# A change to a kernel

A Trainium2 kernel in raw Bass. Each change is traced through the code before it is run; then its result is given, and at the end why.

## The inputs

The reference program's inputs, by name, type and shape:

~~~text
L0_attn_a_u: float32 [2, 512, 256]
L0_attn_a_W_in: float32 [1288, 256]
L0_attn_a_conv_w: float32 [768, 1, 4]
L0_attn_a_conv_b: float32 [768]
L0_attn_a_dt_bias: float32 [8]
L0_attn_a_A_log: float32 [8]
L0_attn_a_D: float32 [8]
L0_attn_a_norm_w: float32 [512]
L0_attn_a_W_out: float32 [256, 512]
L0_attn_b_Wq: float32 [256, 256]
L0_attn_b_bq: float32 [256]
L0_attn_b_Wk: float32 [256, 256]
L0_attn_b_bk: float32 [256]
L0_attn_b_Wv: float32 [256, 256]
L0_attn_b_bv: float32 [256]
L0_attn_b_Wo: float32 [256, 256]
L0_attn_b_bo: float32 [256]
L0_attn_b_pk: float32 [1, 4, 256]
L0_attn_b_pv: float32 [1, 4, 256]
L0_ffn_Wr: float32 [256, 8]
L0_ffn_br: float32 [8]
L0_ffn_W1: float32 [256, 1024]
L0_ffn_b1: float32 [1024]
L0_ffn_W2: float32 [1024, 256]
L0_ffn_b2: float32 [256]
L0_ffn_A1: float32 [8, 16, 256]
L0_ffn_B1: float32 [8, 1024, 16]
L0_ffn_A2: float32 [8, 16, 1024]
L0_ffn_B2: float32 [8, 256, 16]
~~~

## The kernel

This version passes the check below. Parts that the changes do not touch are left out, as marked.

~~~python
import math
from contextlib import ExitStack
import concourse.bass as bass
from concourse import mybir
P = 128
BATCH, SEQ, DM = 2, 512, 256
TPB = SEQ // P
NT = BATCH * TPB
KD = DM // P
EPS = 1e-5
DI, DS, NH, HD, DCONV = 512, 128, 8, 64, 4
CD = DI + 2 * DS
# ... lines 13 to 15 left out
AH, AD, PRE, TOPK = 16, 16, 4, 64
SLOT = 32
QT = AH * SLOT // P
KT = AH * AD // P
HPT = P // SLOT
# ... lines 21 to 27 stand in the diff
SHIFT = 2.0
DIAG = P + PRE
NE, RK, FF = 8, 16, 1024
# ... lines 31 to 43 left out
R_DTB, R_AL, R_D, R_BR, R_B2, R_BV, R_BO = 0, 8, 16, 24, 32, 288, 544
# ... lines 45 to 48 left out
    def sb(name, shape, dt=F32):
        return ctx.enter_context(nc.sbuf_tensor(name, shape, dt))
    T = Tiles()
    T.x = sb("x", [P, NT, DM])
    T.xn = sb("xn", [P, NT, DM])
    T.xnT = sb("xnT", [P, BATCH, KD, SEQ])
    T.ln_st = sb("ln_st", [P, NT, 6])
    T.ln_mv = sb("ln_mv", [P, NT, 2])
    T.ln_ve = sb("ln_ve", [P, NT])
    T.ln_r = sb("ln_r", [P, NT])
    T.cols = sb("cols", [P, NCOL])
    T.rows = sb("rows", [P, NROW])
    T.wq = sb("wq", [P, KD, AH * SLOT])
    T.wk = sb("wk", [P, KD, DM])
    T.wv = sb("wv", [P, KD, DM])
    T.wo = sb("wo", [P, KD, DM])
    T.pre_k = sb("pre_k", [P, KT, PRE])
    T.w_ra = sb("w_ra", [P, KD, NE + P])
    T.w1 = sb("w1", [P, KD, FF])
    T.b1l = sb("b1l", [P, FF])
    T.w2a = sb("w2a", [P, FT, DM + P])
    T.b2l = sb("b2l", [P, DM])
    T.ident = sb("ident", [P, P])
    T.ones = sb("ones", [P, P])
    T.upto = sb("upto", [P, P])
    T.after = sb("after", [P, P])
    T.half = sb("half", [P, NT])
    T.iota16 = sb("iota16", [P, DEPTH])
    T.iota8 = T.iota16[:, 0:NE]
    T.minus1 = sb("minus1", [P, GH])
    T.blocks = sb("blocks", [P, P])
    T.tab = sb("tab", [P, TPB, 4])
    T.ident_b = sb("ident_b", [P, P], BF16)
    T.mask_b = sb("mask_b", [P, DIAG], BF16)
    T.ps = ctx.enter_context(nc.psum_tensor("ps", [P, 8, 512], F32))
    return T
def start_up(nc, T, d):
    with ExitStack() as ctx:
# ... lines 87 to 110 left out
        with nc.Block() as block:
            @block.sync
            def _(sp):
                for dst, src in loads:
                    sp.dma_start(dst, src).then_inc(s_load, 16)
                for dst, src in later_loads:
                    sp.dma_start(dst, src).then_inc(T.s_later, 16)
                sp.wait_ge(s_load, 16 * len(loads))
            @block.gpsimd
            def _(pool):
# ... lines 121 to 161 left out
        def sem(name):
            return ctx.enter_context(nc.semaphore(f"{tag}_{name}"))
        self.T = T
# ... lines 165 to 172 left out
        T, lo, hi = self.T, b * TPB, (b + 1) * TPB
# ... lines 174 to 185 left out
        T, lo, hi = self.T, b * TPB, (b + 1) * TPB
# ... lines 187 to 189 left out
        T = self.T
# ... lines 191 to 197 left out
        T = self.T
# ... lines 199 to 202 left out
        def sb(name, shape, dt=F32):
            return ctx.enter_context(nc.sbuf_tensor("m_" + name, shape, dt))
        def sem(name):
            return ctx.enter_context(nc.semaphore("m_" + name))
        ps = T.ps
# ... lines 208 to 212 left out
        v, rl, na, u, s1, s2, s3, s4, dts, a, dw, _ = [sm[:, i, :] for i in range(12)]
# ... lines 214 to 257 left out
        s_y = sem("y")
# ... lines 259 to 448 left out
            def link(ins):
                done[0] += 1
                ins.then_inc(s_dve, 1)
                dve.wait_ge(s_dve, done[0])
# ... lines 453 to 549 left out
def ffn(nc, T, tag, out=None):
    with ExitStack() as ctx:
        def sb(name, shape, dt=F32):
            return ctx.enter_context(nc.sbuf_tensor(f"{tag}_{name}", shape, dt))
        def sem(name):
            return ctx.enter_context(nc.semaphore(f"{tag}_{name}"))
        ps = T.ps
        lg = sb("lg", [P, NT, NE])
        top = sb("top", [P, NT, NE])
        idx = sb("idx", [P, NT, NE], U32)
        idf = sb("idf", [P, NT, NE])
        neg = sb("neg", [P, NT])
# ... lines 562 to 583 left out
        s_neg = sem("neg")
# ... lines 585 to 588 left out
        s_h0 = sem("h0")
# ... lines 590 to 593 left out
        s_wide = sem("wide")
        s_wTp = sem("wTp")
        s_wT = sem("wT")
        s_rank = sem("rank")
# ... lines 598 to 603 left out
        RT, HB, DN, TP, RK_ACC = (0, 1, 2, 3), (6, 7, 2, 3), (6, 7), 4, (0, 1)
# ... lines 605 to 731 left out
        def _(dve):
            done = [0]
            def link(ins):
                done[0] += 1
                ins.then_inc(s_dve, 1)
                dve.wait_ge(s_dve, done[0])
            def route(b):
                own = slice(b * TPB, (b + 1) * TPB)
# ... lines 740 to 766 left out
            for b in range(BATCH):
# ... lines 768 to 793 left out
                for f in range(FT):
# ... lines 795 to 802 left out
                    dve.tensor_tensor(mixT[:, f, :], part[:, i % 2, 0, :], part[:, i % 2, 1, :],
                                      ALU.add).then_inc(s_mix, 1)
                dve.wait_ge(s_rank, 2 * (b + 1))
# ... lines 806 to 810 left out
                dve.tensor_tensor(t2T[:, :], part[:, 0, 0, :], part[:, 0, 1, :], ALU.add).then_inc(s_t2T, 1)
                dve.wait_ge(s_t2T, b + 1)
                for t in range(TPB):
# ... lines 814 to 817 left out
                    dve.tensor_tensor(T.x[:, g, :], ps[:, DN[t % 2], 0:DM], xa[:, t, :], ALU.add).then_inc(s_x, 1)
            dve.wait_ge(s_x, NT)
        @block.sync
        def _(sp):
            if out is not None:
                for g in range(NT):
                    b, t = divmod(g, TPB)
                    sp.wait_ge(s_x, g + 1)
                    sp.dma_start(out[b, t * P:(t + 1) * P, :], T.x[:, g, :]).then_inc(s_out, 16)
                sp.wait_ge(s_out, 16 * NT)
def attention(nc, T):
    with ExitStack() as ctx:
        def sb(name, shape, dt=F32):
            return ctx.enter_context(nc.sbuf_tensor("a_" + name, shape, dt))
        def sem(name):
            return ctx.enter_context(nc.semaphore("a_" + name))
        ps = T.ps
        WMAX = SEQ + PRE
        ROUNDS = TOPK // 8
        VW = SLOT
# ... lines 838 to 845 stand in the diff
        mom1 = sb("mom1", [P, TPB, AH])
        mom2 = sb("mom2", [P, TPB, AH])
        sd = sb("sd", [P, TPB, AH])
        tmp = sb("tmp", [P, TPB, AH])
        shift = sb("shift", [P, TPB, AH])
        thr0 = sb("thr0", [P, TPB, AH])
        gain = sb("gain", [P, TPB, AH])
        y = sb("y", [P, YR, GH, WMAX])
# ... lines 854 to 862 stand in the diff
        c2 = sb("c2", [P, 2, GH])
        w = sb("w", [P, 8, GH])
        off0 = sb("off0", [P, 2, GH])
        move = sb("move", [P, 2, GH])
        thr1 = sb("thr1", [P, 2, GH])
        thr2 = sb("thr2", [P, 2, GH])
        below = sb("below", [P, GH, WMAX])
        m16 = sb("m16", [P, 2, GH, DEPTH])
# ... lines 871 to 873 left out
        thr = sb("thr", [P, 2, 2, GH])
        bad = sb("bad", [P, 2, GH + 1])
# ... lines 876 to 883 stand in the diff
        o = sb("o", [P, TPB, DM])
        oT = qT[:, :, 0:DM].rearrange("p t (k c) -> p t k c", k=KD)
        xa = qT[:, :, DM:2 * DM]
# ... lines 887 to 889 left out
        s_qkT = sem("qkT")
        s_v = sem("v")
        s_vs = sem("vs")
        s_one = sem("one")
# ... lines 894 to 902 left out
        s_sd = sem("sd")
# ... lines 904 to 910 stand in the diff
        s_thr1 = sem("thr1")
        s_thr2 = sem("thr2")
# ... lines 913 to 924 stand in the diff
        s_vt = sem("vt")
        s_pv = sem("pv")
# ... lines 927 to 933 left out
        s_gen = sem("gen")
        s_ht = sem("ht")
        s_low = sem("low")
        block = ctx.enter_context(nc.Block())
        QB, VB = (2, 3, 4, 5), (6, 7)
        KTB, GB, QTB, QGB = (2, 3), (4, 5), (2, 3), ((6, 7), (0, 1))
        SC, TB, HT, OB = (2, 4), (6, 7), 1, 0
        FB, FO = (2, 3, 4, 5), (6, 7)
        GPT = AH // GH
# ... lines 943 to 953 stand in the diff
            return (place_of(g)[1] + 1) * P + PRE
        def banks(g, u):
            if width(g) <= SEQ:
# ... lines 957 to 963 stand in the diff
        def _(pe):
            def project(b):
# ... lines 966 to 968 left out
                for i in range(KT + QT):
                    wt, m = (T.wk, i) if i < KT else (T.wq, i - KT)
                    if i >= 4:
                        pe.wait_ge(s_qkT, b * (KT + QT) + i - 3)
# ... lines 973 to 976 left out
                for t in range(TPB):
                    if t >= 2:
                        pe.wait_ge(s_vs, b * TPB + t - 1)
# ... lines 980 to 983 left out
                pe.wait_ge(s_qkT, (b + 1) * (KT + QT))
            def moments(b):
# ... lines 986 to 1002 left out
                pe.wait_ge(s_vs, (b + 1) * TPB)
                for t in range(TPB):
# ... lines 1005 to 1014 left out
                    for m in range(QT):
                        q = qT[:, m, t * P:(t + 1) * P]
                        pe.matmul(ps[:, QGB[t % 2][0], m * P:(m + 1) * P], q, gram[:, m % KT, :], start=True, stop=True)
                        last = pe.matmul(ps[:, QGB[t % 2][1], m * HPT:(m + 1) * HPT], q, k_sum[:, m % KT, :],
# ... lines 1019 to 1070 stand in the diff
                if g:
                    pe.wait_ge(s_on, g)
                pe.transpose(ps[:, OB, 0:P], ohT[:, :], T.ident[:, :]).then_inc(s_back, 1)
            def turn_tokens(n):
                t = n % TPB
                pe.wait_ge(s_on, (n // TPB + 1) * GPB)
# ... lines 1077 to 1088 left out
            for b in range(BATCH):
                project(b)
# ... lines 1091 to 1111 stand in the diff
                    finish(n)
                pe.wait_ge(s_x, (b + 1) * TPB)
        @block.scalar
        def _(act):
            act.activation(bqs[:, :], T.cols[:, C_BQ:C_BQ + QT], ACT.Copy, scale=AD ** -0.5).then_inc(s_bqs, 1)
            act.wait_ge(s_bqs, 1)
            def project(b):
                norm.scalar(act, b)
                for i in range(KT + QT):
                    m = i if i < KT else i - KT
                    act.wait_ge(s_qk, b * (KT + QT) + i + 1)
                    if i >= KT:
                        ins = act.activation(qT[:, m, :], ps[:, QB[i % 4], :], ACT.Identity, bias=bqs[:, m:m + 1],
                                             scale=AD ** -0.5)
                    else:
# ... lines 1127 to 1135 stand in the diff
                for t in range(TPB):
                    act.wait_ge(s_qt, b * TPB + t + 1)
                    if t >= 2:
                        act.wait_ge(s_mom, b * TPB + t - 1)
                    act.activation(q_tok[:, t % 2, :], ps[:, QTB[t % 2], :], ACT.Copy).then_inc(s_qtok, 1)
                act.wait_ge(s_var, b + 1)
                act.activation(tmp[:, :, :], sd[:, :, :], ACT.Sqrt).then_inc(s_sd, 1)
            def count(g, n, bias, out, done, used):
                if g >= 2:
                    act.wait_ge(used, g - 1)
                if g:
                    act.wait_ge(done, g * GH)
                for u in range(GH):
# ... lines 1149 to 1174 stand in the diff
                    act.wait_ge(s_back, g)
                act.activation(ohT[:, :], ps[:, HT, 0:P], ACT.Copy).then_inc(s_ohT, 1)
            def turn_out(n):
                act.wait_ge(s_oTp, n + 1)
                act.activation(oT[:, n % TPB, :, :], ps[:, FB[n % TPB], 0:DM].rearrange("p (k t) -> p k t", k=KD),
# ... lines 1180 to 1203 stand in the diff
        def _(pool):
            done = [0]
            def link(ins):
                done[0] += 1
# ... lines 1208 to 1217 stand in the diff
                    pool.wait_ge(s_y, b * GPB * GH)
                    pool.wait_ge(s_c0, b * GPB * GH)
                link(pool.tensor_tensor(tmp[:, :, :], mom1[:, :, :], mom1[:, :, :], ALU.mult))
                link(pool.tensor_tensor(sd[:, :, :], mom2[:, :, :], tmp[:, :, :], ALU.subtract))
                pool.tensor_scalar(sd[:, :, :], sd[:, :, :], 1e-20, None, ALU.max).then_inc(s_var, 1)
                pool.wait_ge(s_sd, b + 1)
                pool.tensor_scalar(thr0[:, :, :], tmp[:, :, :], SHIFT, None, ALU.mult)
                pool.tensor_tensor(gain[:, :, :], tmp[:, :, :], T.tab[:, :, 1:2].to_broadcast([P, TPB, AH]), ALU.mult)
                link(pool.tensor_tensor(sd[:, :, :], tmp[:, :, :], T.tab[:, :, 0:1].to_broadcast([P, TPB, AH]),
# ... lines 1227 to 1239 stand in the diff
                off1, diff, square, far, rise, least, over, step = (w[:, i, :] for i in range(8))
                link(pool.tensor_scalar(off1, c1[:, q, :], float(2 * AIM - width(g)), None, ALU.add))
                pool.tensor_tensor(diff, off1, off0[:, q, :], ALU.subtract)
# ... lines 1243 to 1250 left out
                link(pool.tensor_tensor(step, step, over, ALU.mult))
                if g >= 2:
# ... lines 1253 to 1258 stand in the diff
                if t * P + 1 + PRE <= TOPK:
                    pool.tensor_scalar(thr[:, q, 0, :], thr[:, q, 0, :], T.tab[:, t, 2:3], T.tab[:, t, 3:4], ALU.mult,
# ... lines 1261 to 1286 stand in the diff
            def signal(ins):
                done[0] += 1
                ins.then_inc(s_dve, 1)
            def link(ins):
                signal(ins)
                dve.wait_ge(s_dve, done[0])
            def moments(b):
# ... lines 1294 to 1301 left out
                for t in range(TPB):
# ... lines 1303 to 1309 left out
                    link(dve.scalar_tensor_tensor(prod[:, :], ps[:, QGB[t % 2][0], :], 1.0 / SEQ, q_tok[:, t % 2, :],
                                                  ALU.mult, ALU.mult))
# ... lines 1312 to 1350 stand in the diff
                if stage == 0:
                    dve.wait_ge(s_m16, (g + 1) * GH)
                    dve.wait_ge(s_c2, (g + 1) * GH)
                    ins = dve.tensor_tensor(place[:, :, :], rank[:, t, :].unsqueeze(1).to_broadcast(shape),
                                            c2[:, q, :].unsqueeze(2).to_broadcast(shape), ALU.is_equal)
                    signal(ins)
                dve.wait_ge(s_dve, done[0])
                if stage == 1:
                    for n in range(2):
                        ins = dve.tensor_tensor(picked[:, n, :, :], place[:, :, :], m16[:, q, :, n:n + DEPTH - 1],
                                                ALU.mult)
# ... lines 1362 to 1368 stand in the diff
                    dve.scalar_tensor_tensor(bad[:, q, 0:GH], thr[:, q, 1, :], 0.0, thr[:, q, 0, :], ALU.max, ALU.is_ge,
                                             accum_out=bad[:, q, GH:GH + 1]).then_inc(s_rank, 1)
            def general(g, u):
                wd = width(g)
                yu = y[:, g % YR, u, 0:wd]
                dve.max(m8[:, 0, :], yu).then_inc(s_gen, 1)
                n = 1
                for r in range(ROUNDS):
                    dve.wait_ge(s_gen, n)
                    dve.match_replace(left[:, 0:wd], m8[:, r, :], yu if r == 0 else left[:, 0:wd],
                                      SENT).then_inc(s_gen, 1)
                    n += 1
                    dve.wait_ge(s_gen, n)
# ... lines 1382 to 1419 stand in the diff
                dve.tensor_tensor(T.x[:, n, :], ps[:, FO[n % 2], 0:DM], xa[:, n % TPB, :], ALU.add).then_inc(s_x, 1)
# ... lines 1421 to 1474 stand in the diff
        T = place(nc, ctx)
        T.s_later = ctx.enter_context(nc.semaphore("s_later"))
        with nc.sbuf_tensor("w_in", [P, KD, IN_PROJ], F32) as w_in, nc.sbuf_tensor("w_out", [P, ET, DM], F32) as w_out:
# ... lines 1478 to 1482 left out
        attention(nc, T)
# ... lines 1484 to 1494 stand in the diff
        lo, hi = -8.0, 8.0
        for _ in range(60):
            mid = 0.5 * (lo + hi)
            if 0.5 * (1.0 + math.erf(mid / math.sqrt(2.0))) < share:
                lo = mid
# ... lines 1500 to 1521 left out
        for odd in range(2):
# ... lines 1523 to 1557 left out
~~~

## The check

Each version is built for the chip and then run in the instruction-level simulator with its race detector on. The run must end, and the outputs must be finite and agree with the reference within bounds. A version can fail by a data race, a semaphore race, a deadlock, NaN or inf, wrong values, a read of memory that it has not written, or a refusal by the build. The simulator fills memory that was never written with NaN and refuses most reads of bytes that still belong to an earlier tile. The race detector takes semaphore waits and drains, with what follows from them, as order. Queue order serves between TensorE's matmuls and transposes, except in the row-tile case below; on another engine it does not order a compute instruction's write after an earlier compute instruction's read, whatever the distance. It also counts as data races, when nothing orders them, two engines on one PSUM bank and 32-partition quadrant, reads included; two matmuls from different row tiles of one tiling mode into one bank and quadrant; and two Pool instructions in which different Q7 cores both read or both write the same 16 partitions, the cores being counted from each operand's start partition. A wait on an engine's compute instruction covers its earlier compute instructions. Most reads of SBUF or PSUM bytes last written under another tensor's name are refused, padding included.

## Change 1, to the kernel above

~~~diff
--- before.py
+++ after.py
@@ -21,7 +21,7 @@
 SENT = -3.0e38
 NEG = -1.0e30
 GH = 4
-YR, ER, NR = 5, 3, 4
+YR, ER = 5, 4
 DEPTH = 16
 AIM = TOPK - DEPTH // 2
 FAR = (DEPTH - 1.5) ** 2
@@ -838,8 +838,8 @@
         TAIL = GH * PRE
         qT = sb("qT", [P, QT, SEQ])
         kT = sb("kT", [P, KT, WMAX])
-        v = sb("v", [P, TPB, AH, VW])
-        v_tail = sb("v_tail", [TAIL, TPB, AH, VW])
+        v = sb("v", [P, TPB, KT, 2, HPT, VW])
+        v_tail = sb("v_tail", [TAIL, TPB, KT, 2, HPT, VW])
         bqs = sb("bqs", [P, QT])
         gram = sb("gram", [P, KT, P])
         k_sum = sb("k_sum", [P, KT, HPT])
@@ -854,9 +854,13 @@
         k_tok = y[:, 0, :, 0:DM]
         q_tok = y[:, 1, 0:2, 0:SEQ]
         prod = y[:, 1, 2, 0:SEQ]
-        E = sb("E", [P, ER, GH, WMAX])
+        mb = sb("mb", [P, 2, GH, WMAX], BF16)
         ymax = sb("ymax", [P, YR, GH])
-        nmax = sb("nmax", [P, NR, GH])
+        nh = sb("nh", [P, 2, GH], BF16)
+        nl = sb("nl", [P, 2, GH, PRE], BF16)
+        mt = sb("mt", [P, 2, GH, PRE], BF16)
+        nmax = sb("nmax", [P, 2, GH])
+        k_end = sb("k_end", [P, KT, TPB, GH, PRE])
         junk = sb("junk", [P, 3, GH, WMAX], BF16)
         c0 = sb("c0", [P, 2, GH])
         c1 = sb("c1", [P, 2, GH])
@@ -876,8 +880,7 @@
         flags = sb("flags", [P, 2, GH + 1])
         left = sb("left", [P, WMAX])
         m8 = sb("m8", [P, ROUNDS, 8])
-        prT = sb("prT", [P, 2, SEQ])
-        tail = sb("tail", [P, 2, TAIL])
+        prT = sb("prT", [P, ER, SEQ])
         tailT = sb("tailT", [TAIL, P])
         ohT = sb("ohT", [P, P])
         rinv = sb("rinv", [P, 2, GH])
@@ -904,7 +907,7 @@
         s_thr0 = sem("thr0")
         s_sc = sem("sc")
         s_y = sem("y")
-        s_nmax = sem("nmax")
+        s_neg = sem("neg")
         s_c0 = sem("c0")
         s_c1 = sem("c1")
         s_c2 = sem("c2")
@@ -913,12 +916,12 @@
         s_m16 = sem("m16")
         s_rank = sem("rank")
         s_flag = sem("flag")
-        s_E = sem("E")
-        s_sel = sem("sel")
-        s_tp = sem("tp")
+        s_mb = sem("mb")
+        s_mt = sem("mt")
+        s_st = sem("st")
+        s_kend = sem("kend")
         s_pT = sem("pT")
-        s_tail = sem("tail")
-        s_tt = sem("tt")
+        s_tl = sem("tl")
         s_tailT = sem("tailT")
         s_ohT = sem("ohT")
         s_back = sem("back")
@@ -943,11 +946,15 @@
         GPB = TPB * GPT
         LAG = 4
         def place_of(g):
-            half, j = divmod(g % GPB, GPB // 2)
-            return g // GPB, ((1, 2), (3, 0))[half][j % 2], j // 2 * GH
-        def tile_of(h):
-            odd, half, slot = h % 2, h // 2 // HPT, h // 2 % HPT
-            return odd * KT + half, half, SLOT * slot
+            sizes, j = divmod(g % GPB, GPB // 2)
+            odd, half = divmod(j // 2, KT)
+            return g // GPB, ((1, 2), (3, 0))[sizes][j % 2], odd, half
+        def own_heads(ap, g):
+            _, _, odd, half = place_of(g)
+            return ap.rearrange("p (half slot odd) -> p half slot odd", half=KT, odd=2)[:, half, :, odd]
+        def head_of(g, u):
+            _, _, odd, half = place_of(g)
+            return half * 2 * HPT + 2 * u + odd
         def by_head(ap):
             return ap.rearrange("p (half slot odd) -> p odd half slot", half=KT, odd=2)
         def width(g):
@@ -957,7 +964,7 @@
                 return ps[:, SC[0] + u, :]
             return ps[:, SC[u % 2]:SC[u % 2] + 2, :].rearrange("p a c -> p (a c)")
         def steps(b):
-            return range(b * GPB - 1, (b + 1) * GPB + LAG)
+            return range(b * GPB - 1, (b + 1) * GPB + LAG + 1)
         def mine(b, g):
             return b * GPB <= g < (b + 1) * GPB
         @block.tensor
@@ -1019,52 +1026,77 @@
                                          start=True, stop=True)
                     last.then_inc(s_qg, 1)
                 pe.wait_ge(s_mom, (b + 1) * TPB)
-                pe.wait_ge(s_one, 4)
+                pe.wait_ge(s_one, 5)
                 pe.wait_ge(s_vt, 16 * (b + 1) * (GH + 1))
-            def scores(g, u):
-                b, t, h0 = place_of(g)
-                h = h0 + u
-                if width(g) > SEQ and u >= 2:
-                    pe.wait_ge(s_y, g * GH + u - 1)
+                pe.wait_ge(s_kend, (b + 1) * 2 * HPT)
+            def scores(g, us):
+                b, t, odd, half = place_of(g)
+                mq, lo, top = odd * KT + half, t * P, min(width(g), SEQ)
+                if width(g) > SEQ and us[0] >= 2:
+                    pe.wait_ge(s_y, g * GH + us[0])
                 elif g:
                     pe.wait_ge(s_y, g * GH)
-                mq, m, r = tile_of(h)
-                q = qT[r:r + SLOT, mq, t * P:(t + 1) * P]
-                out = banks(g, u)
-                lo, top = t * P, min(width(g), SEQ)
-                pe.matmul(out[:, 0:top], q, kT[r:r + SLOT, m, 0:top], start=True, stop=False, skip_group_check=True)
-                last = pe.matmul(out[:, lo:top], T.ident_b[:, :], T.mask_b[:, 0:top - lo], start=False, stop=True,
-                                 skip_group_check=True)
-                if width(g) > SEQ:
-                    pe.matmul(out[:, SEQ:WMAX], q, kT[r:r + SLOT, m, SEQ:WMAX], start=True, stop=False,
-                              skip_group_check=True)
-                    last = pe.matmul(out[:, SEQ:WMAX], T.ident_b[:, :], T.mask_b[:, P:DIAG], start=False, stop=True,
-                                     skip_group_check=True)
-                last.then_inc(s_sc, 1)
-            def turn_tails(g):
-                pe.wait_ge(s_tail, g + 1)
+                for u in us:
+                    own = slice(u * SLOT, (u + 1) * SLOT)
+                    pe.matmul(banks(g, u)[:, 0:top], qT[own, mq, t * P:(t + 1) * P], kT[own, half, 0:top], start=True,
+                              stop=False, skip_group_check=True)
+                for u in us:
+                    own = slice(u * SLOT, (u + 1) * SLOT)
+                    if width(g) > SEQ:
+                        pe.matmul(banks(g, u)[:, SEQ:WMAX], qT[own, mq, t * P:(t + 1) * P], kT[own, half, SEQ:WMAX],
+                                  start=True, stop=False, skip_group_check=True)
+                for u in us:
+                    last = pe.matmul(banks(g, u)[:, lo:top], T.ident_b[:, :], T.mask_b[:, 0:top - lo], start=False,
+                                     stop=True, skip_group_check=True)
+                    if width(g) > SEQ:
+                        last = pe.matmul(banks(g, u)[:, SEQ:WMAX], T.ident_b[:, :], T.mask_b[:, P:DIAG], start=False,
+                                         stop=True, skip_group_check=True)
+                    last.then_inc(s_sc, 1)
+            def across_tail(g):
+                b, t, odd, half = place_of(g)
+                mq, q, out = odd * KT + half, g % 2, ps[0:TAIL, HT, P:2 * P]
+                pe.wait_ge(s_mt, g + 1)
+                pe.wait_ge(s_neg, g + 1)
                 if g:
                     pe.wait_ge(s_ohT, g)
-                pe.transpose(ps[0:TAIL, HT, P:2 * P], tail[:, g % 2, :], T.ident[:, :]).then_inc(s_tt, 1)
-            def turn(g, u):
-                t, i = place_of(g)[1], g * GH + u
+                pe.matmul(out, k_end[:, half, t, :, :].rearrange("p u c -> p (u c)"), qT[:, mq, t * P:(t + 1) * P],
+                          start=True, stop=False, skip_group_check=True)
+                pe.matmul(out, mt[:, q, :, :].rearrange("p u c -> p (u c)"), T.ident_b[:, :], start=False, stop=False,
+                          skip_group_check=True)
+                pe.matmul(out, nl[:, q, :, :].rearrange("p u c -> p (u c)"), T.ident_b[:, :], start=False, stop=True,
+                          skip_group_check=True).then_inc(s_tl, 1)
+            def across(g, us):
+                b, t, odd, half = place_of(g)
+                mq, q, wide = odd * KT + half, g % 2, (t + 1) * P
+                i = g * GH + us[0]
                 if i >= 2:
-                    pe.wait_ge(s_pT, i - 1)
+                    pe.wait_ge(s_pT, i)
                 for j in range(t + 1):
-                    last = pe.transpose(ps[:, TB[i % 2], j * P:(j + 1) * P], E[:, g % ER, u, j * P:(j + 1) * P],
-                                        T.ident[:, :])
-                last.then_inc(s_tp, 1)
-            def values(g, u):
-                b, t, h0 = place_of(g)
-                i = g * GH + u
-                pe.wait_ge(s_pT, i + 1)
+                    for u in us:
+                        own = slice(u * SLOT, (u + 1) * SLOT)
+                        pe.matmul(ps[:, TB[u % 2], j * P:(j + 1) * P], kT[own, half, j * P:(j + 1) * P],
+                                  qT[own, mq, t * P:(t + 1) * P], start=(j == 0), stop=False, skip_group_check=True)
+                for u in us:
+                    out = ps[:, TB[u % 2], 0:wide]
+                    for j in range(t + 1):
+                        pe.matmul(out[:, j * P:(j + 1) * P], mb[:, q, u, j * P:(j + 1) * P], T.ident_b[:, :],
+                                  start=False, stop=False, skip_group_check=True)
+                    every = T.ident_b[:, :].unsqueeze(1).to_broadcast([P, t + 1, P])
+                    pe.matmul(out, nh[:, q, u:u + 1].to_broadcast([P, P]), every, start=False, stop=False,
+                              skip_group_check=True)
+                    pe.matmul(out, nl[:, q, u, 0:1].to_broadcast([P, P]), every, start=False, stop=True,
+                              skip_group_check=True).then_inc(s_st, 1)
+            def values(g, us):
+                b, t, odd, half = place_of(g)
+                pe.wait_ge(s_pT, g * GH + us[-1] + 1)
                 for j in range(t + 1):
-                    last = pe.matmul(ps[u * SLOT:(u + 1) * SLOT, HT, 0:P], v[:, j, h0 + u, :],
-                                     prT[:, i % 2, j * P:(j + 1) * P], start=(j == 0), stop=False,
-                                     skip_group_check=True)
+                    for u in us:
+                        last = pe.matmul(ps[u * SLOT:(u + 1) * SLOT, HT, 0:P], v[:, j, half, odd, u, :],
+                                         prT[:, u, j * P:(j + 1) * P], start=(j == 0), stop=False,
+                                         skip_group_check=True)
                 last.then_inc(s_pv, 1)
-                if u == GH - 1:
-                    pe.matmul(ps[:, HT, 0:P], v_tail[:, t, h0:h0 + GH, :].rearrange("p h c -> p (h c)"), tailT[:, :],
+                if us[-1] == GH - 1:
+                    pe.matmul(ps[:, HT, 0:P], v_tail[:, t, half, odd, :, :].rearrange("p u c -> p (u c)"), tailT[:, :],
                               start=False, stop=True, skip_group_check=True).then_inc(s_ht, 1)
             def turn_back(g):
                 pe.wait_ge(s_ohT, g + 1)
@@ -1091,21 +1123,19 @@
                 moments(b)
                 for k in steps(b):
                     first = (GH if width(k + 1) <= SEQ else 2) if mine(b, k + 1) else 0
-                    for u in range(first):
-                        scores(k + 1, u)
+                    if first:
+                        scores(k + 1, range(first))
+                    if mine(b, k - LAG - 1):
+                        turn_back(k - LAG - 1)
                     if mine(b, k - LAG):
-                        g = k - LAG
-                        turn_tails(g)
-                        turn(g, 0)
-                        for u in range(GH):
-                            if u + 1 < GH:
-                                turn(g, u + 1)
-                            values(g, u)
-                    if mine(b, k + 1):
-                        for u in range(first, GH):
-                            scores(k + 1, u)
+                        across_tail(k - LAG)
+                        across(k - LAG, (0, 1))
+                    if first == 2:
+                        scores(k + 1, (2, 3))
                     if mine(b, k - LAG):
-                        turn_back(k - LAG)
+                        across(k - LAG, (2, 3))
+                        values(k - LAG, (0, 1))
+                        values(k - LAG, (2, 3))
                 for n in range(b * TPB, (b + 1) * TPB):
                     turn_tokens(n)
                 for n in range(b * TPB, (b + 1) * TPB):
@@ -1127,9 +1157,19 @@
                         ins = act.activation(kT[:, m, 0:SEQ], ps[:, QB[i % 4], :], ACT.Identity,
                                              bias=T.cols[:, C_BK + m:C_BK + m + 1])
                     ins.then_inc(s_qkT, 1)
+            def key_ends(b):
+                act.wait_ge(s_one, 5)
+                act.wait_ge(s_qkT, b * (KT + QT) + KT)
+                if b:
+                    act.wait_ge(s_ht, b * GPB)
+                for u in range(HPT):
+                    own = slice(u * SLOT, (u + 1) * SLOT)
+                    act.activation(k_end[own, :, 0:TPB - 1, u, :], kT[own, :, P:SEQ].rearrange(
+                        "p m (t c) -> p m t c", c=P)[:, :, :, 0:PRE], ACT.Copy).then_inc(s_kend, 1)
+                    act.activation(k_end[own, :, TPB - 1, u, :], kT[own, :, SEQ:WMAX], ACT.Copy).then_inc(s_kend, 1)
             def moments(b):
                 if b:
-                    act.wait_ge(s_sel, b * GPB * GH)
+                    act.wait_ge(s_mb, b * GPB * GH)
                 for j in range(TPB):
                     act.wait_ge(s_kt, b * TPB + j + 1)
                     act.activation(k_tok[:, j, :], ps[:, KTB[j % 2], 0:DM], ACT.Copy).then_inc(s_ktok, 1)
@@ -1149,26 +1189,20 @@
                     if done is s_c0:
                         act.wait_ge(s_y, g * GH + u + 1)
                     act.activation(junk[:, n, u, 0:width(g)], y[:, g % YR, u, 0:width(g)], ACT.Sign,
-                                   bias=bias[:, u:u + 1], scale=-1.0,
+                                   bias=bias(u), scale=-1.0,
                                    accum_out=out[:, g % 2, u:u + 1]).then_inc(done, 1)
             def exponents(g):
-                act.wait_ge(s_nmax, g + 1)
-                if g >= ER:
-                    act.wait_ge(s_tp, (g - ER + 1) * GH)
+                t = place_of(g)[1]
+                act.wait_ge(s_tl, g + 1)
+                if g:
+                    act.wait_ge(s_ht, g)
+                act.activation(tailT[:, :], ps[0:TAIL, HT, P:2 * P], ACT.Exp).then_inc(s_tailT, 1)
                 for u in range(GH):
-                    act.activation(E[:, g % ER, u, 0:width(g)], y[:, g % YR, u, 0:width(g)], ACT.Exp,
-                                   bias=nmax[:, g % NR, u:u + 1]).then_inc(s_E, 1)
-            def turn(g):
-                t = place_of(g)[1]
-                act.wait_ge(s_tt, g + 1)
-                act.activation(tailT[:, :], ps[0:TAIL, HT, P:2 * P], ACT.Copy).then_inc(s_tailT, 1)
-                for u in range(GH):
-                    i = g * GH + u
-                    act.wait_ge(s_tp, i + 1)
-                    if i >= 2:
-                        act.wait_ge(s_pv, i - 1)
-                    act.activation(prT[:, i % 2, 0:(t + 1) * P], ps[:, TB[i % 2], 0:(t + 1) * P],
-                                   ACT.Copy).then_inc(s_pT, 1)
+                    act.wait_ge(s_st, g * GH + u + 1)
+                    if g:
+                        act.wait_ge(s_pv, 2 * (g - 1) + 1 + u // 2)
+                    act.activation(prT[:, u, 0:(t + 1) * P], ps[:, TB[u % 2], 0:(t + 1) * P],
+                                   ACT.Exp).then_inc(s_pT, 1)
             def take_heads(g):
                 act.wait_ge(s_ht, g + 1)
                 if g:
@@ -1180,24 +1214,23 @@
                                ACT.Copy).then_inc(s_oT, 1)
             for b in range(BATCH):
                 project(b)
+                key_ends(b)
                 moments(b)
                 act.wait_ge(s_thr0, b + 1)
                 for k in steps(b):
+                    if mine(b, k - LAG - 1):
+                        take_heads(k - LAG - 1)
+                    if mine(b, k - 1):
+                        act.wait_ge(s_thr1, k)
+                        count(k - 1, 1, lambda u: thr1[:, (k - 1) % 2, u:u + 1], c1, s_c1, s_thr2)
+                    if mine(b, k):
+                        t = place_of(k)[1]
+                        count(k, 0, lambda u: thr0[:, t, head_of(k, u):head_of(k, u) + 1], c0, s_c0, s_thr1)
+                    if mine(b, k - LAG):
+                        exponents(k - LAG)
                     if mine(b, k - 2):
                         act.wait_ge(s_thr2, k - 1)
-                        count(k - 2, 2, thr2[:, k % 2, :], c2, s_c2, s_rank)
-                    if mine(b, k):
-                        _, t, h0 = place_of(k)
-                        count(k, 0, thr0[:, t, h0:h0 + GH], c0, s_c0, s_thr1)
-                    if mine(b, k - 1):
-                        act.wait_ge(s_thr1, k)
-                        count(k - 1, 1, thr1[:, (k - 1) % 2, :], c1, s_c1, s_thr2)
-                    if mine(b, k - 2):
-                        exponents(k - 2)
-                    if mine(b, k - LAG):
-                        turn(k - LAG)
-                    if mine(b, k - LAG):
-                        take_heads(k - LAG)
+                        count(k - 2, 2, lambda u: thr2[:, k % 2, u:u + 1], c2, s_c2, s_rank)
                 for n in range(b * TPB, (b + 1) * TPB):
                     turn_out(n)
         @block.gpsimd
@@ -1208,10 +1241,11 @@
                 ins.then_inc(s_pool, 1)
                 pool.wait_ge(s_pool, done[0])
             pool.tensor_copy(kT[:, :, SEQ:WMAX], T.pre_k[:, :, :]).then_inc(s_one, 1)
-            pool.memset(v[:, :, :, AD:AD + 1], 1.0).then_inc(s_one, 1)
-            pool.memset(v[:, :, :, AD + 1:VW], 0.0).then_inc(s_one, 1)
-            pool.memset(v_tail[:, :, :, :], 0.0).then_inc(s_one, 1)
-            pool.wait_ge(s_one, 4)
+            pool.memset(v[:, :, :, :, :, AD:AD + 1], 1.0).then_inc(s_one, 1)
+            pool.memset(v[:, :, :, :, :, AD + 1:VW], 0.0).then_inc(s_one, 1)
+            pool.memset(v_tail[:, :, :, :, :, :], 0.0).then_inc(s_one, 1)
+            pool.memset(k_end[:, :, :, :, :], 0.0).then_inc(s_one, 1)
+            pool.wait_ge(s_one, 5)
             def first_thresholds(b):
                 pool.wait_ge(s_mom, (b + 1) * TPB)
                 if b:
@@ -1227,13 +1261,12 @@
                                         ALU.mult))
                 pool.tensor_tensor(shift[:, :, :], sd[:, :, :], mom1[:, :, :], ALU.subtract).then_inc(s_thr0, 1)
             def newton(g):
-                _, t, h0 = place_of(g)
-                q = g % 2
-                t0 = thr0[:, t, h0:h0 + GH]
+                t, q = place_of(g)[1], g % 2
+                t0 = own_heads(thr0[:, t, :], g)
                 if g >= 2:
                     pool.wait_ge(s_c1, (g - 1) * GH)
                 link(pool.tensor_scalar(off0[:, q, :], c0[:, q, :], float(2 * AIM - width(g)), None, ALU.add))
-                link(pool.tensor_tensor(move[:, q, :], off0[:, q, :], gain[:, t, h0:h0 + GH], ALU.mult))
+                link(pool.tensor_tensor(move[:, q, :], off0[:, q, :], own_heads(gain[:, t, :], g), ALU.mult))
                 pool.tensor_tensor(thr1[:, q, :], t0, move[:, q, :], ALU.add).then_inc(s_thr1, 1)
             def secant(g):
                 q = g % 2
@@ -1253,6 +1286,17 @@
                     pool.wait_ge(s_c2, (g - 1) * GH)
                     pool.wait_ge(s_m16, (g - 1) * GH)
                 pool.tensor_tensor(thr2[:, q, :], thr1[:, q, :], step, ALU.subtract).then_inc(s_thr2, 1)
+            def negate(g):
+                q = g % 2
+                if g >= 2:
+                    pool.wait_ge(s_st, (g - 1) * GH)
+                    pool.wait_ge(s_tl, g - 1)
+                pool.wait_ge(s_y, (g + 1) * GH)
+                link(pool.tensor_scalar(nmax[:, q, :], ymax[:, g % YR, :], -1.0, None, ALU.mult))
+                pool.tensor_tensor(nmax[:, q, :], nmax[:, q, :], own_heads(shift[:, place_of(g)[1], :], g), ALU.add)
+                link(pool.tensor_copy(nh[:, q, :], nmax[:, q, :]))
+                pool.tensor_tensor(nl[:, q, :, :], nmax[:, q, :].unsqueeze(2).to_broadcast([P, GH, PRE]),
+                                   nh[:, q, :].unsqueeze(2).to_broadcast([P, GH, PRE]), ALU.subtract).then_inc(s_neg, 1)
             def spread_flags(g):
                 t, q = place_of(g)[1], g % 2
                 pool.wait_ge(s_rank, g + 1)
@@ -1261,26 +1305,22 @@
                                        ALU.add)
                     link(pool.tensor_scalar(bad[:, q, :], bad[:, q, :], T.tab[:, t, 2:3], None, ALU.mult))
                 if g >= 2:
-                    pool.wait_ge(s_sel, (g - 1) * GH)
+                    pool.wait_ge(s_mb, (g - 1) * GH)
                 pool.partition_all_reduce(flags[:, q, :], bad[:, q, :], P, RADD).then_inc(s_flag, 1)
             for b in range(BATCH):
                 norm.gpsimd(pool, b)
             for b in range(BATCH):
                 first_thresholds(b)
                 for k in steps(b):
-                    if mine(b, k):
-                        pool.wait_ge(s_y, (k + 1) * GH)
-                        if k >= NR:
-                            pool.wait_ge(s_E, (k - NR + 1) * GH)
-                        pool.tensor_scalar(nmax[:, k % NR, :], ymax[:, k % YR, :], -1.0, None,
-                                           ALU.mult).then_inc(s_nmax, 1)
-                        pool.wait_ge(s_c0, (k + 1) * GH)
-                        newton(k)
                     if mine(b, k - 1):
                         pool.wait_ge(s_c1, k * GH)
                         secant(k - 1)
-                    if mine(b, k - 2):
-                        spread_flags(k - 2)
+                    if mine(b, k):
+                        pool.wait_ge(s_c0, (k + 1) * GH)
+                        newton(k)
+                    if mine(b, k - 3):
+                        negate(k - 3)
+                        spread_flags(k - 3)
         @block.vector
         def _(dve):
             done = [0]
@@ -1312,39 +1352,39 @@
                     squares = prod[:, :].rearrange("p (odd half slot c) -> p odd half slot c", odd=2, half=KT, slot=HPT)
                     dve.tensor_reduce(by_head(mom2[:, t, :]), squares, AX_X, ALU.add).then_inc(s_mom, 1)
             def take_scores(g, u):
-                b, t, h0 = place_of(g)
+                b, t, odd, half = place_of(g)
+                h = head_of(g, u)
                 dve.wait_ge(s_thr0, b + 1)
                 if g >= YR and u == 0:
-                    dve.wait_ge(s_E, (g - YR + 1) * GH)
                     dve.wait_ge(s_c2, (g - YR + 1) * GH)
-                    dve.wait_ge(s_nmax, g - YR + 1)
-                    dve.wait_ge(s_sel, (g - YR + 1) * GH)
+                    dve.wait_ge(s_neg, g - YR + 1)
+                    dve.wait_ge(s_mb, (g - YR + 1) * GH)
                 i = g * GH + u
                 dve.wait_ge(s_sc, i + 1)
                 dve.tensor_scalar(y[:, g % YR, u, 0:width(g)], banks(g, u)[:, 0:width(g)],
-                                  shift[:, t, h0 + u:h0 + u + 1], None, ALU.add, ALU.max,
+                                  shift[:, t, h:h + 1], None, ALU.add, ALU.max,
                                   accum_out=ymax[:, g % YR, u:u + 1]).then_inc(s_y, 1)
-            def largest_below(g):
+            def largest_below(g, stage):
                 q = g % 2
-                dve.wait_ge(s_thr2, g + 1)
-                if g >= 2:
-                    dve.wait_ge(s_rank, g - 1)
-                if g:
-                    dve.wait_ge(s_m16, g * GH)
-                for stage in range(4):
-                    for u in range(GH):
-                        yu, z = y[:, g % YR, u, 0:width(g)], below[:, u, 0:width(g)]
-                        if stage:
-                            dve.wait_ge(s_low, (g * 3 + stage - 1) * GH + u + 1)
-                        if stage == 0:
-                            dve.scalar_tensor_tensor(z, yu, thr2[:, q, u:u + 1], yu, ALU.is_lt,
-                                                     ALU.mult).then_inc(s_low, 1)
-                        elif stage == 1:
-                            dve.max(m16[:, q, u, 0:8], z).then_inc(s_low, 1)
-                        elif stage == 2:
-                            dve.match_replace(z, m16[:, q, u, 0:8], z, SENT).then_inc(s_low, 1)
-                        else:
-                            dve.max(m16[:, q, u, 8:16], z).then_inc(s_m16, 1)
+                if stage == 0:
+                    dve.wait_ge(s_thr2, g + 1)
+                    if g >= 2:
+                        dve.wait_ge(s_rank, g - 1)
+                    if g:
+                        dve.wait_ge(s_m16, g * GH)
+                for u in range(GH):
+                    yu, z = y[:, g % YR, u, 0:width(g)], below[:, u, 0:width(g)]
+                    if stage:
+                        dve.wait_ge(s_low, (g * 3 + stage - 1) * GH + u + 1)
+                    if stage == 0:
+                        dve.scalar_tensor_tensor(z, yu, thr2[:, q, u:u + 1], yu, ALU.is_lt,
+                                                 ALU.mult).then_inc(s_low, 1)
+                    elif stage == 1:
+                        dve.max(m16[:, q, u, 0:8], z).then_inc(s_low, 1)
+                    elif stage == 2:
+                        dve.match_replace(z, m16[:, q, u, 0:8], z, SENT).then_inc(s_low, 1)
+                    else:
+                        dve.max(m16[:, q, u, 8:16], z).then_inc(s_m16, 1)
             def find_rank(g, stage):
                 t, q = place_of(g)[1], g % 2
                 shape = [P, GH, DEPTH - 1]
@@ -1362,7 +1402,7 @@
                     signal(ins)
                 elif stage == 2:
                     if g >= 2:
-                        dve.wait_ge(s_sel, (g - 1) * GH)
+                        dve.wait_ge(s_mb, (g - 1) * GH)
                         dve.wait_ge(s_flag, g - 1)
                     signal(dve.tensor_reduce(thr[:, q, :, :], picked[:, :, :, :], AX_X, ALU.add))
                 elif stage == 3:
@@ -1382,38 +1422,40 @@
                     if r + 1 < ROUNDS:
                         dve.max(m8[:, r + 1, :], left[:, 0:wd]).then_inc(s_gen, 1)
                         n += 1
-                dve.scalar_tensor_tensor(E[:, g % ER, u, 0:wd], left[:, 0:wd], SENT, E[:, g % ER, u, 0:wd],
-                                         ALU.is_equal, ALU.mult).then_inc(s_gen, 1)
+                dve.tensor_scalar(left[:, 0:wd], left[:, 0:wd], SENT, NEG, ALU.not_equal, ALU.mult).then_inc(s_gen, 1)
                 dve.wait_ge(s_gen, n + 1)
+                dve.tensor_tensor(yu, yu, left[:, 0:wd], ALU.add).then_inc(s_gen, 1)
+                dve.wait_ge(s_gen, n + 2)
                 dve.sem_clear(s_gen)
-            def probabilities(g):
+            def choose(g):
                 q, wd = g % 2, width(g)
                 dve.wait_ge(s_flag, g + 1)
-                dve.wait_ge(s_E, (g + 1) * GH)
+                if g >= 2:
+                    dve.wait_ge(s_st, (g - 1) * GH)
+                    dve.wait_ge(s_tl, g - 1)
                 any_head = dve.value_load(flags[0:1, q, GH:GH + 1].bitcast(I32))
                 with dve.If(any_head > 0):
                     for u in range(GH):
                         bad_head = dve.value_load(flags[0:1, q, u:u + 1].bitcast(I32))
                         with dve.If(bad_head > 0):
                             general(g, u)
-                            dve.memset(thr[:, q, 0, u:u + 1], SENT)
+                            dve.memset(thr[:, q, 0, u:u + 1], 0.1 * NEG)
                             dve.drain()
                 for u in range(GH):
-                    dve.scalar_tensor_tensor(E[:, g % ER, u, 0:wd], y[:, g % YR, u, 0:wd], thr[:, q, 0, u:u + 1],
-                                             E[:, g % ER, u, 0:wd], ALU.is_ge, ALU.mult).then_inc(s_sel, 1)
-            def take_tail(g):
+                    dve.tensor_scalar(mb[:, q, u, 0:wd], y[:, g % YR, u, 0:wd], thr[:, q, 0, u:u + 1], NEG, ALU.is_lt,
+                                      ALU.mult).then_inc(s_mb, 1)
+                dve.wait_ge(s_mb, (g + 1) * GH)
+                dve.wait_ge(s_neg, g + 1)
                 t = place_of(g)[1]
-                dve.wait_ge(s_sel, (g + 1) * GH)
-                if g >= 2:
-                    dve.wait_ge(s_tt, g - 1)
-                dve.tensor_copy(tail[:, g % 2, :].rearrange("p (h c) -> p h c", h=GH),
-                                E[:, g % ER, :, (t + 1) * P:(t + 1) * P + PRE]).then_inc(s_tail, 1)
+                dve.tensor_tensor(mt[:, q, :, :], mb[:, q, :, (t + 1) * P:(t + 1) * P + PRE],
+                                  nh[:, q, :].unsqueeze(2).to_broadcast([P, GH, PRE]), ALU.add).then_inc(s_mt, 1)
             def normalise(g):
-                _, t, h0 = place_of(g)
+                _, t, odd, half = place_of(g)
                 dve.wait_ge(s_back, g + 1)
                 ov = ps[:, OB, 0:P].rearrange("p (h d) -> p h d", h=GH)
                 link(dve.reciprocal(rinv[:, g % 2, :], ov[:, :, AD]))
-                dve.tensor_tensor(o[:, t, h0 * AD:(h0 + GH) * AD].rearrange("p (h d) -> p h d", h=GH), ov[:, :, 0:AD],
+                mine_o = o[:, t, :].rearrange("p (half slot odd d) -> p half slot odd d", half=KT, odd=2, d=AD)
+                dve.tensor_tensor(mine_o[:, half, :, odd, :], ov[:, :, 0:AD],
                                   rinv[:, g % 2, :].unsqueeze(2).to_broadcast([P, GH, AD]), ALU.mult).then_inc(s_on, 1)
             def residual(n):
                 dve.wait_ge(s_f, n + 1)
@@ -1421,54 +1463,56 @@
             for b in range(BATCH):
                 if b == 0:
                     norm.vector(dve, 0)
-                dve.wait_ge(s_one, 4)
+                dve.wait_ge(s_one, 5)
                 for t in range(TPB if b == 0 else 0):
                     link(dve.tensor_scalar(rank[:, t, :], T.iota16[:, 0:DEPTH - 1], 2.0,
                                            float((t + 1) * P + PRE - 2 * (TOPK - 1)), ALU.mult, ALU.add))
                 for t in range(TPB):
                     dve.wait_ge(s_v, b * TPB + t + 1)
-                    dve.tensor_tensor(v[:, t, :, 0:AD], ps[:, VB[t % 2], 0:DM].rearrange("p (h d) -> p h d", h=AH),
-                                      T.rows[:, R_BV:R_BV + DM].rearrange("p (h d) -> p h d", h=AH),
-                                      ALU.add).then_inc(s_vs, 1)
+                    for half in range(KT):
+                        cols = slice(half * P, (half + 1) * P)
+                        ins = dve.tensor_tensor(
+                            v[:, t, half, :, :, 0:AD].rearrange("p odd slot d -> p slot odd d"),
+                            ps[:, VB[t % 2], cols].rearrange("p (slot odd d) -> p slot odd d", slot=HPT, odd=2),
+                            T.rows[:, R_BV + half * P:R_BV + (half + 1) * P].rearrange(
+                                "p (slot odd d) -> p slot odd d", slot=HPT, odd=2), ALU.add)
+                    ins.then_inc(s_vs, 1)
                 if b + 1 < BATCH:
                     norm.vector(dve, b + 1)
                 moments(b)
                 for k in steps(b):
+                    if mine(b, k - LAG):
+                        choose(k - LAG)
+                    for u in range(GH):
+                        if u == 2 and mine(b, k - 2):
+                            for stage in range(3):
+                                largest_below(k - 2, stage)
+                        if mine(b, k + 1):
+                            take_scores(k + 1, u)
+                        if mine(b, k - 3):
+                            find_rank(k - 3, u)
                     if mine(b, k - 2):
-                        largest_below(k - 2)
-                    if mine(b, k + 1):
-                        take_scores(k + 1, 0)
-                        take_scores(k + 1, 1)
+                        largest_below(k - 2, 3)
                     if mine(b, k - LAG - 1):
                         normalise(k - LAG - 1)
-                    if mine(b, k - 3):
-                        probabilities(k - 3)
-                    for stage in range(4):
-                        if mine(b, k - 2):
-                            find_rank(k - 2, stage)
-                        if mine(b, k + 1) and stage in (1, 2):
-                            take_scores(k + 1, stage + 1)
-                    if mine(b, k - 3):
-                        take_tail(k - 3)
                 dve.wait_ge(s_sc, (b + 1) * GPB * GH)
                 for t in range(TPB):
                     ins = dve.tensor_tensor(xa[:, t, :], T.x[:, b * TPB + t, :], T.rows[:, R_BO:R_BO + DM], ALU.add)
                 link(ins)
-                normalise((b + 1) * GPB - 1)
                 for n in range(b * TPB, (b + 1) * TPB):
                     residual(n)
             dve.wait_ge(s_x, NT)
         @block.sync
         def _(sp):
-            sp.wait_ge(s_one, 4)
+            sp.wait_ge(s_one, 5)
             for b in range(BATCH):
                 if b:
                     sp.wait_ge(s_ht, b * GPB)
                 sp.wait_ge(s_vs, (b + 1) * TPB)
                 for u in range(GH):
                     rows = slice(u * PRE, (u + 1) * PRE)
-                    sp.dma_start(v_tail[rows, 0:TPB - 1, u:AH:GH, :], v[0:PRE, 1:TPB, u:AH:GH, :]).then_inc(s_vt, 16)
-                sp.dma_start(v_tail[:, TPB - 1, :, :], T.pre_v).then_inc(s_vt, 16)
+                    sp.dma_start(v_tail[rows, 0:TPB - 1, :, :, u, :], v[0:PRE, 1:TPB, :, :, u, :]).then_inc(s_vt, 16)
+                sp.dma_start(v_tail[:, TPB - 1, :, :, :, :], T.pre_v).then_inc(s_vt, 16)
             sp.wait_ge(s_vt, 16 * BATCH * (GH + 1))
 def hybrid_layer(nc, d, out):
     with ExitStack() as ctx:
@@ -1484,11 +1528,11 @@
         ffn(nc, T, "f2", out)
 def prefix_values(pv):
     import numpy as np
-    p = np.zeros((GH, PRE, AH // GH, GH, SLOT), pv.dtype)
+    p = np.zeros((GH, PRE, KT, 2, HPT, SLOT), pv.dtype)
     for u in range(GH):
-        p[u, :, :, u, :AD] = pv.reshape(PRE, AH // GH, GH, AD)[:, :, u]
-        p[u, :, :, u, AD] = 1
-    return p.reshape(GH * PRE, AH, SLOT)
+        p[u, :, :, :, u, :AD] = pv.reshape(PRE, KT, HPT, 2, AD)[:, :, u]
+        p[u, :, :, :, u, AD] = 1
+    return p.reshape(GH * PRE, KT, 2, HPT, SLOT)
 def threshold_table():
     import numpy as np
     def quantile(share):
~~~

### Trace

1. The diff, hunk by hunk.
 - Constants: `YR, ER = 5, 4`; `NR` goes.
 - Buffers: `v`, `v_tail` become `[.., TPB, KT, 2, HPT, VW]`. `E` and `tail` go. `mb`, `nh`, `nl`, `mt` (BF16), `k_end` and a two-slot `nmax` come. `prT` has four slots.
 - Semaphores: `s_nmax, s_E, s_sel, s_tp, s_tail, s_tt` go; `s_neg, s_mb, s_mt, s_st, s_kend, s_tl` come.
 - Helpers: `place_of` returns odd and half; `own_heads`, `head_of` are new; `steps` runs one step longer.
 - PE: `scores` by groups of heads, `across_tail`, `across` (banks 6, 7), `values` by pairs (bank 1), a new step order.
 - ACT: `key_ends`, `exponents` from PSUM, counts with a lambda bias, a new order.
 - Pool: a fifth `s_one`, `negate`, a later `spread_flags`.
 - DVE: `largest_below` by stage, `choose`, a new `v` layout, `normalise` inside the steps.
 - SP: DMAs of the new `v_tail` layout; `prefix_values` to match.

2. Space. `E` gave back 3·4·516·4 = 24768 bytes a partition. New: `mb` 2·4·516·2 = 8256, `prT` +4096, `k_end` 2·4·4·4·4 = 512, and small ones. The total falls.

3. PE scores. With t = 0..2 the width is 132, 260 or 388, so heads 0..3 go to banks 2..5, one row tile a bank. With t = 3 the width is 516: heads 0 and 1 take banks 2-3 and 4-5, heads 2 and 3 follow after `pe.wait_ge(s_y, g * GH + us[0])`, which is g·4+2, both heads read. Do two row tiles meet in one bank? That wait separates them, so no.

4. `across`. Heads 0 and 2 share bank 6 from different row tiles. For heads (2,3), i = 4g+2 and `pe.wait_ge(s_pT, i)` needs the exps of heads 0 and 1. For (0,1), s_pT ≥ 4g covers group g−1. `start=(j == 0)` clears the bank's bits once; column blocks j ≥ 1 then overwrite, and the mask, `nh` and `nl` matmuls add. A stationary operand broadcast from `nh` against the identity gives nh[q] in every row c, as intended.

5. Bank 1. `across_tail(g)` waits `s_ohT` ≥ g, so ACT has read group g−1. ACT's tail exp reads bank 1 before it writes `prT`, and `values` waits on `s_pT` of 4g+2, which covers the earlier ACT instruction. PE therefore does not write that bank beside the read. `tailT` reuse waits `s_ht` ≥ g. `prT[u]` reuse waits `s_pv` 2(g−1)+1 for u = 0, 1 and 2g for u = 2, 3, matching one increment a pair.

6. Deadlock, middle step k. DVE `choose(k-4)` needs `s_flag` k−3 from Pool `spread_flags(k-4)` at step k−1, which needs `s_rank` k−3 from `find_rank(k-4, 3)` at step k−1. That needs `s_m16` and `s_c2` of group k−4, both made at step k−2. PE `across_tail(k-4)` needs `s_mt` from the start of DVE's step k and `s_neg` from Pool's step k−1. ACT's `count(k, 0)` needs scores taken at step k−1. No cycle appears. The last k is (b+1)·GPB+LAG, where k−LAG−1 is the last group, so the removed final `normalise` is replaced.

7. Is slot reuse of `y` safe? Group k+1 lands on k−4's slot (YR = 5). `choose(k-4)` comes first and `take_scores` waits `s_mb` (g−4)·4, `s_c2` and `s_neg`. Yes. `general` rewrites `y` after `s_flag`, hence after the c2 counts.

8. `mb[q]` and `mt[q]` are rewritten after `s_st` (g−1)·GH and `s_tl` g−1, which close the PE reads of g−2. `s_tl` follows `s_mt`, so DVE's own earlier read of `mb` is ordered too. `nh` and `nl` are rewritten after the same two waits.

9. Selection. Future keys are now excluded only by `mb`, so the short-row threshold in `T.tab[:, t, 3:4]` must lie above the masked scores. The line that fills that table is left out. `general` sets 0.1·NEG, which masks them.

10. `key_ends` waits `s_one` 5 (after the memset and the prefix copy) and its own `s_qkT`; for b = 1 also `s_ht`. It increments 8 times a batch, equal to 2·HPT. Pool's `v_tail` memset is before the DMAs through `s_one` 5.

11. `negate`, instruction by instruction, at g = 0. `link(pool.tensor_scalar(nmax[:, q, :], ymax...` writes `nmax` and waits. Then `pool.tensor_tensor(nmax[:, q, :], nmax[:, q, :], own_heads(shift...), ALU.add)` writes `nmax` again, with no `then_inc` and no wait. The next instruction is `link(pool.tensor_copy(nh[:, q, :], nmax[:, q, :]))`, which reads those bytes. `link` issues its argument first and waits after it, so the wait orders only what follows the copy. Does anything else order the read after the write?

12. No semaphore stands between them, and there is no drain. Queue order on Pool is not completion: the Trainium skill's GPSIMD page says completion gates what waits on the semaphore and does not hold back the next Pool instruction. Both operands start at partition 0, so each core reads only its own partitions and silicon may well be right; the check, however, takes waits and drains as order outside TensorE. The printed Pool chains agree: `newton` links `off0` and `move` before each is read, and `first_thresholds` links `tmp` and `sd`. The later `nl` read of `nmax` is covered by the copy's link; the copy itself is not.

13. The DVE neighbours were tested in the same way. `largest_below` waits on `s_low` between stages, `general` counts `s_gen`, and `choose` waits `s_mb` before it reads `mb` for `mt`, with a drain after the memset of `thr`. These close.

14. Weighing. The unordered write and read of `nmax` happen at the first `negate`, on every schedule and in every group. The unseen table value would show only as wrong outputs at the end. The forecast is a data race on `nmax` between Pool's add and Pool's copy into `nh`.

Verdict before the run: it fails with a data race (chance of passing: 10 in 100).

### Result

The version failed with a data race.

~~~text
RaceCondition: Single-core race (core 0)
READ(a_nmax) without proper synchronization with prior op WRITE(a_nmax) which is Pool instruction #137, but this READ is only synchronized with Pool instructions through #136.
Prior Instruction I-6005 :  PL TensorTensor wait:S[a_pool]>=30 out=[dt.float32@a_nmax_set:[[8, 128], [1, 4]]] in=[dt.float32@a_nmax_set:[[8, 128], [1, 4]], dt.float32@a_shift_set+16:[[64, 128], [2, 4]]] op=AluOpType.add 
Current Instruction I-6006 :  PL TensorCopy out=[dt.bfloat16@a_nh_set:[[8, 128], [1, 4]]] in=[dt.float32@a_nmax_set:[[8, 128], [1, 4]]]  update:S[a_pool]++1
~~~

## Trying a fix

Step 11 found this fault: Pool instruction #137 is the unlinked add into `nmax` in `negate`, I-6005. The `TensorCopy` into `nh`, I-6006, reads those bytes while synchronized only through #136, the linked multiply by -1. The add must be waited for.

~~~diff
--- before.py
+++ after.py
@@ -1294,5 +1294,6 @@
                 pool.wait_ge(s_y, (g + 1) * GH)
                 link(pool.tensor_scalar(nmax[:, q, :], ymax[:, g % YR, :], -1.0, None, ALU.mult))
-                pool.tensor_tensor(nmax[:, q, :], nmax[:, q, :], own_heads(shift[:, place_of(g)[1], :], g), ALU.add)
+                link(pool.tensor_tensor(nmax[:, q, :], nmax[:, q, :], own_heads(shift[:, place_of(g)[1], :], g),
+                                        ALU.add))
                 link(pool.tensor_copy(nh[:, q, :], nmax[:, q, :]))
                 pool.tensor_tensor(nl[:, q, :, :], nmax[:, q, :].unsqueeze(2).to_broadcast([P, GH, PRE]),
~~~

`link` makes the add raise `s_pool` and Pool wait for it before the copy into `nh`; the copy's own link still covers the read for `nl`. `done` counts the extra increment, and `s_pool` is raised by `link` alone in the printed code, so no deadlock follows. No space is added. The main risk is a fault hidden behind this early race, above all a short-row threshold in `T.tab` that leaves future keys unmasked in `mb`. Chance of passing: 82 in 100.

The patched version passed the check.

The run confirms that waiting on the add orders it before the copy into `nh`, and that no second fault hid behind the race under this check, the feared `T.tab` threshold included; it was not run on a chip. The patch cures the fault and keeps the whole change. It gives up letting the copy be issued before the add is done. The printed code shows no further place to mend.

## Why change 1 failed

The rule comes from the check: on Pool, queue order does not order a read after an earlier write. The Trainium skill's GPSIMD page agrees that completion holds back only what waits on the semaphore. Its measured stale read, however, concerns a different core's partitions. Harm on a chip is unclear (not run).

Before the change, Pool wrote `nmax` in one instruction with `.then_inc(s_nmax, 1)`, and `exponents` on ACT waited for `s_nmax`. No printed Pool instruction read it.

The trace in hindsight. Steps 11 and 12 decided it, and both hold.

One clause of step 9 is false: the 0.1·NEG is set not by `general` but by `choose`, in `dve.memset(thr[:, q, 0, u:u + 1], 0.1 * NEG)` after its call of `general`; the forecast did not rest on it.

Step 9 also left open the line that fills `T.tab[:, t, 3:4]`. The patched version leaves that threshold, the PSUM order, the slot reuse and the step order as they were, so the passing check settles those doubts as far as it reaches. The slot in the message, `a_nmax_set` without offset, is that of an even group, which fits step 14's first `negate`.

To carry over. When an instruction on an engine other than TensorE reads bytes that an earlier instruction of the same engine wrote, check that a wait that covers the write, or a drain, stands between them; a helper that waits after its own instruction does not guard that instruction's inputs.
